# A change to a kernel

A Trainium2 kernel in raw Bass. Each change is traced through the code before it is run; then its result is given, and at the end why.

## The inputs

From the reference program:

~~~python
kernel_name = 'mk_xattn_ffn_d2_seqx_r4_30d0ad'
~~~

The reference program's inputs, by name, type and shape:

~~~text
x: float32 [4, 1024, 256]
ctx_768: float32 [4, 77, 192]
L0_xattn_Wq: float32 [256, 1024]
L0_xattn_Wk: float32 [192, 1024]
L0_xattn_Wv: float32 [192, 1024]
L0_xattn_Wo: float32 [1024, 256]
L0_xattn_bo: float32 [256]
L0_ffn_gate_w: float32 [8, 256]
L0_ffn_W1: float32 [8, 384, 256]
L0_ffn_W2: float32 [8, 256, 192]
L0_ffn_Ws1: float32 [768, 256]
L0_ffn_Ws2: float32 [256, 384]
L1_xattn_Wq: float32 [256, 256]
L1_xattn_bq: float32 [256]
L1_xattn_Wk: float32 [192, 256]
L1_xattn_bk: float32 [256]
L1_xattn_Wv: float32 [192, 256]
L1_xattn_bv: float32 [256]
L1_xattn_Wo: float32 [256, 256]
L1_xattn_bo: float32 [256]
L1_xattn_ln_gamma: float32 [256]
L1_xattn_ln_beta: float32 [256]
L1_ffn_weight: float32 [256, 256]
L1_ffn_bias: float32 [256]
~~~

## The kernel

This version passes the check below. Parts that the changes do not touch are left out, as marked.

~~~python
from contextlib import ExitStack
import concourse.bass as bass
from concourse import mybir
ALU = mybir.AluOpType
ACT = mybir.ActivationFunctionType
AX_X = mybir.AxisListType.X
F32 = mybir.dt.float32
F32R = mybir.dt.float32r
BF16 = mybir.dt.bfloat16
I32 = mybir.dt.int32
ds = bass.ds
P = 128
D = 256
DC = D // P
B, N = 4, 1024
T = B * N
TB = 512
TJ = TB // P
NBLK = T // TB
# ... lines 20 to 29 left out
def layer_norm_stats(dve, x_tile, stats, mean_var, ready_sem):
    for j in range(TJ):
        dve.bn_stats(stats[:, j, :], x_tile(j))
    dve.drain()
    for j in range(TJ):
        last = dve.bn_aggr(mean_var[:, j, :], stats[:, j, :])
    last.then_inc(ready_sem, 1)
def inverse_std(gp, g, rstd, var, eps_sem, eps_count, ready_sem):
    gp.tensor_tensor(rstd[:, :], var, g["eps"][:, :], ALU.add).then_inc(eps_sem, 1)
    gp.wait_ge(eps_sem, eps_count)
    gp.tensor_tensor(rstd[:, :], rstd[:, :], g["minus_half"][:, :], ALU.pow).then_inc(ready_sem, 1)
# ... lines 41 to 56 left out
def attention0_weights(nc, g, w, ctx):
    sb = lambda name, shape, dt: ctx.enter_context(nc.sbuf_tensor(name, shape, dt))
# ... lines 59 to 65 left out
    with ExitStack() as tmp:
        t = lambda name, shape, dt: tmp.enter_context(nc.sbuf_tensor(name, shape, dt))
        sem = lambda name: tmp.enter_context(nc.semaphore(name))
# ... lines 69 to 84 left out
        with nc.Block() as block:
            @block.sync
            def _(sp):
                sp.dma_start(ctxs[:, :, :], w["ctx_768"].rearrange("b k c -> k b c")).then_inc(ctx_in, 16)
                for dst, src, s in ((wks, w["L0_xattn_Wk"], wk_in), (wvs, w["L0_xattn_Wv"], wv_in)):
                    sp.dma_start(dst[:, :, :], src.rearrange("(c p) n -> p c n", p=CP)).then_inc(s, 16)
                sp.dma_start(wqs[:, :, :], w["L0_xattn_Wq"].rearrange("(c p) n -> p c n", p=P)).then_inc(wq_in, 16)
                sp.dma_start(wos[:, :, :], w["L0_xattn_Wo"].rearrange("(c p) n -> p c n", p=P)).then_inc(wo_in, 16)
                sp.dma_start(g["bo0"][:, :], w["L0_xattn_bo"].partition_broadcast(P)).then_inc(bo_in, 16)
                sp.dma_start(g["x"][:, :, :, :], w["x"].rearrange("b (n p j) d -> p (b n) j d", p=P, j=TJ)).then_inc(x_in, 16)
                sp.wait_ge(bo_in, 16)
                sp.wait_ge(x_in, 16)
            @block.gpsimd
            def _(gp):
                gp.memset(g["ident"][:, :], 0.0).then_inc(ident_zero, 1)
                gp.wait_ge(ident_zero, 1)
                gp.affine_select(out=g["ident"][:, :], in_=g["ident"][:, :], compare_op=ALU.not_equal, fill=1.0,
                                 base=0, pattern=[[-1, P]], channel_multiplier=1).then_inc(ident_done, 1)
                gp.memset(g["minus_half"][:, :], -0.5)
                gp.memset(g["half"][:, :], 0.5)
                gp.memset(g["eps"][:, :], LN_EPS)
                for i in range(2):
                    gp.memset(f32(g["kbd"][i][:, :, :]), 0.0)
                    gp.memset(f32(g["vz"][i][:, :]), 0.0)
            @block.scalar
            def _(act):
# ... lines 111 to 117 left out
                for u in range(2, K_USE):
                    act.wait_ge(bank_mm, u + 1)
                    act.activation(g["wqT"][0][:, 2 * (u - 2):2 * (u - 1), :], bank[u][:, :].rearrange("p (a d) -> p a d", a=2),
                                   ACT.Copy, scale=DH0 ** -0.5).then_inc(bank_hi, 1)
# ... lines 122 to 127 left out
            def _(dve):
# ... lines 129 to 136 left out
                for u in range(2, K_USE):
                    dve.wait_ge(bank_hi, u + 1)
                    pair2 = slice(2 * (u - 2), 2 * (u - 1))
                    dve.scalar_tensor_tensor(g["wqT"][1][:, pair2, :], bank[u][:, :].rearrange("p (a d) -> p a d", a=2),
                                             DH0 ** -0.5, f32(g["wqT"][0][:, pair2, :]), ALU.mult, ALU.subtract).then_inc(bank_lo, 1)
# ... lines 142 to 186 left out
def attention0(nc, g):
    with ExitStack() as ctx:
        sb = lambda name, shape, dt: ctx.enter_context(nc.sbuf_tensor(name, shape, dt))
        sem = lambda name: ctx.enter_context(nc.semaphore(name))
# ... lines 191 to 194 left out
        stats, mean_var, rstd = sb("stats0", [P, TJ, 6], F32), sb("mean_var0", [P, TJ, 2], F32), sb("rstd0", [P, TJ], F32)
# ... lines 196 to 231 left out
        def x_tile(b, blk):
            return lambda j: g["x"][:, ds(b * BPB + blk, 1), j, :].rearrange("p a d -> p (a d)")
        with nc.Block() as block:
            @block.gpsimd
            def _(gp):
                def normalize(b, t):
                    for k in range(NB):
                        gp.wait_ge(inv_ready, b * TB_BANKS + t * NB + k + 1)
                        pr = probs_of(t, k)
                        gp.tensor_tensor(pr, pr, row_inv[t % 2][:, heads(k)].unsqueeze(2).to_broadcast([P, BANK_HEADS[k], KEYS]),
                                         ALU.mult).then_inc(prob_ready, 1)
                def block_rstd(b, blk):
                    gp.wait_ge(mv_ready, b * BPB + blk + 1)
# ... lines 245 to 257 left out
                def batch(b, nxt):
# ... lines 259 to 269 left out
            def _(act):
                def diagonals(b, kind):
                    for half in range(2):
                        r, *dst = diagonal(0, half)
                        act.activation(dst[kind], (g["kT"], g["vT"])[kind][r, :, ds(b * KEYS, KEYS)], ACT.Copy).then_inc(bd_hi, 1)
# ... lines 275 to 284 left out
                def exps(b, t, k):
# ... lines 286 to 290 left out
                    for n, h in enumerate(range(BANK_HEAD0[k], BANK_HEAD0[k] + BANK_HEADS[k])):
                        last = act.activation(prob[t % 2][:, h * KEYS:(h + 1) * KEYS],
                                              score[t % 2][k][:, n * KEYS:(n + 1) * KEYS], ACT.Exp,
                                              bias=neg_max[t % 2][:, h:h + 1])
# ... lines 295 to 326 left out
                def batch(b, nxt):
# ... lines 328 to 347 left out
            def _(dve):
# ... lines 349 to 357 left out
                def norm_of(b, blk):
                    dve.wait_ge(rstd_ready, b * BPB + blk + 1)
# ... lines 360 to 371 left out
                def maxima(b, t, k):
                    dve.wait_ge(score_mm, b * TB_BANKS + t * NB + k + 1)
                    dve.tensor_reduce(neg_max[t % 2][:, heads(k)], scores_of(t, k), AX_X, ALU.max, negate=True).then_inc(max_ready, 1)
                def sums(b, t):
                    for k in range(NB):
                        dve.wait_ge(exp_done, b * TB_BANKS + t * NB + k + 1)
                        dve.tensor_reduce(row_sum[:, heads(k)], probs_of(t, k), AX_X, ALU.add).then_inc(sum_done, 1)
# ... lines 379 to 392 left out
                def add_out(b, t):
# ... lines 394 to 397 left out
                    dve.tensor_tensor(x_tile(b, blk)(j), acc[:, 0:D], x_tile(b, blk)(j), ALU.add).then_inc(out_added, 1)
# ... lines 399 to 422 left out
                def batch(b, nxt):
# ... lines 424 to 456 left out
            def _(pe):
# ... lines 458 to 538 left out
                def batch(b, nxt):
# ... lines 540 to 569 left out
def experts_weights(nc, g, w, ctx):
    sb = lambda name, shape, dt: ctx.enter_context(nc.sbuf_tensor(name, shape, dt))
# ... lines 572 to 574 left out
    g["before"] = sb("before", [P, E, E], F32)
    with ExitStack() as tmp:
        t = lambda name, shape, dt: tmp.enter_context(nc.sbuf_tensor(name, shape, dt))
        sem = lambda name: tmp.enter_context(nc.semaphore(name))
# ... lines 579 to 581 left out
        bank = [tmp.enter_context(nc.psum_tensor(f"w1_bank{i}", [P, 512], F32)) for i in range(8)]
# ... lines 583 to 598 left out
        with nc.Block() as block:
# ... lines 600 to 616 left out
            def _(gp):
                gp.memset(g["before"][:, :, :], 1.0).then_inc(ones_done, 1)
                gp.wait_ge(ones_done, 1)
                gp.affine_select(out=g["before"][:, :, :], in_=g["before"][:, :, :], compare_op=ALU.is_gt, fill=0.0,
                                 base=0, pattern=[[1, E], [-1, E]], channel_multiplier=0)
# ... lines 622 to 644 left out
            def _(act):
                for n, use in enumerate(uses):
                    src, hi = moved(use, n, 0)
                    act.wait_ge(bank_mm, n + 1)
                    act.activation(hi, src, ACT.Copy).then_inc(bank_hi, 1)
            @block.vector
            def _(dve):
                for n, use in enumerate(uses):
                    src, hi = moved(use, n, 0)
                    _, lo = moved(use, n, 1)
                    dve.wait_ge(bank_hi, n + 1)
                    dve.tensor_tensor(lo, src, f32(hi), ALU.subtract).then_inc(bank_lo, 1)
def experts(nc, g, scratch):
    with ExitStack() as ctx:
        sb = lambda name, shape, dt: ctx.enter_context(nc.sbuf_tensor(name, shape, dt))
        pb = lambda name: ctx.enter_context(nc.psum_tensor(name, [P, 512], F32))
        xn = sb("xn1", [P, TJ, D], F32)
        xnT = [[sb(f"xnT1_{s}_{i}", [P, DC, TB], F32R) for i in range(2)] for s in range(2)]
        stats, mean_var, rstd = sb("stats1", [P, TJ, 6], F32), sb("mean_var1", [P, TJ, 2], F32), sb("rstd1", [P, TJ], F32)
# ... lines 664 to 672 left out
        py, pg = [pb(f"py{s}") for s in range(2)], [pb(f"pg{s}") for s in range(2)]
        acc = [pb(f"acc1_{s}") for s in range(2)]
        tr, pgate = pb("tr1"), pb("pgate")
        names = ("mv_ready", "eps_done", "rstd_ready", "xn_ready", "tr_mm", "tr_hi", "tr_lo", "gate_mm", "gmax_done", "logit_ready",
# ... lines 677 to 679 left out
        s = {n: ctx.enter_context(nc.semaphore(n + "1")) for n in names}
# ... lines 681 to 724 left out
        def pe_block(pe, n, par, nxt):
            for c in range(HCH):
                if c + 2 < HCH:
                    pe_up(pe, n, par, c + 2)
                elif nxt:
                    pe_up(pe, n + 1, 1 - par, c + 2 - HCH)
                pe_down(pe, n, c)
                if nxt and c in PE_STEPS:
                    pe_next(pe, n + 1, 1 - par, PE_STEPS.index(c))
# ... lines 734 to 747 left out
        def act_block(act, n, par, nxt):
            for c in range(HCH):
                if c + 1 < HCH:
                    act_silu(act, n, par, c + 1)
                elif nxt:
                    act_silu(act, n + 1, 1 - par, 0)
                act.wait_ge(s["hid_done"], HCH * n + c + 1)
                act.activation(hidT[c % 3][0][:, :], hid[c % 3][:, :], ACT.Copy).then_inc(s["hid_hi"], 1)
                if nxt and c in ACT_STEPS:
                    act_next(act, n + 1, 1 - par, ACT_STEPS.index(c))
        def gp_next(gp, n):
            gp.wait_ge(s["mv_ready"], n + 1)
            inverse_std(gp, g, rstd, mean_var[:, :, 1], s["eps_done"], n + 1, s["rstd_ready"])
        def gp_block(gp, n, par, nxt):
            if nxt:
                gp_next(gp, n + 1)
            gp.wait_ge(s["w_all_in"], 4 * 16 * (n + 1))
            for c in range(SHARED, HCH):
                gp.wait_ge(s["silu_done"], HCH * n + c + 1)
                bank = (HCH * par + c) % 2
                gp.tensor_tensor(gated[bank][:, :], gated[bank][:, :], weight_all[:, c - SHARED, :], ALU.mult).then_inc(s["silu_weighted"], 1)
        def x_tile(n):
            return lambda j: g["x"][:, ds(n, 1), j, :].rearrange("p a d -> p (a d)")
        def dve_next(dve, n, par, part):
            if part == 0:
                layer_norm_stats(dve, x_tile(n), stats, mean_var, s["mv_ready"])
            elif part == 1:
                dve.wait_ge(s["rstd_ready"], n + 1)
                for j in range(TJ):
                    last = dve.tensor_scalar(xn[:, j, :], x_tile(n)(j), mean_var[:, j, 0:1], rstd[:, j:j + 1], ALU.subtract, ALU.mult)
# ... lines 778 to 782 left out
            elif part == 2 + DC:
                dve.wait_ge(s["gate_mm"], 2 * (n + 1))
                logits = pgate[:, 0:TJ * E].rearrange("p (j e) -> p j e", e=E)
                dve.tensor_reduce(gmax[:, :], logits, AX_X, ALU.max).then_inc(s["gmax_done"], 1)
# ... lines 787 to 789 left out
            else:
                dve.wait_ge(s["expv_ready"], n + 1)
                dve.tensor_reduce(gsum[:, :], expv[:, :, :], AX_X, ALU.add).then_inc(s["gsum_done"], 1)
# ... lines 793 to 795 left out
                dve.tensor_tensor(route[:, :, :], expv[:, :, :], ginv[:, :].unsqueeze(2).to_broadcast([P, TJ, E]),
                                  ALU.mult).then_inc(s["route_done"], 1)
# ... lines 798 to 803 left out
                dve.tensor_tensor(tie[:, :, :, :], tie[:, :, :, :], g["before"][:, :, :].unsqueeze(1).to_broadcast([P, TJ, E, E]),
                                  ALU.mult).then_inc(s["tied_done"], 1)
# ... lines 806 to 808 left out
                dve.tensor_reduce(rank[:, :, :], above[:, :, :, :], AX_X, ALU.add).then_inc(s["rank_done"], 1)
                dve.wait_ge(s["rank_done"], n + 1)
                dve.scalar_tensor_tensor(weight[:, :, :], rank[:, :, :], float(TOP_K), route[:, :, :], ALU.is_lt, ALU.mult).then_inc(s["weight_ready"], 1)
        def dve_hidden(dve, n, par, c):
# ... lines 813 to 817 left out
            dve.tensor_tensor(hid[c % 3][:, :], py[bank][:, :], gated[bank][:, :], ALU.mult).then_inc(s["hid_done"], 1)
        def dve_block(dve, n, par, nxt):
# ... lines 820 to 829 left out
            for a in range(2):
                xa = g["x"][:, ds(n, 1), 2 * a:2 * a + 2, :].rearrange("p a j d -> p (a j d)")
                last = dve.tensor_tensor(xa, acc[a][:, :], xa, ALU.add)
            last.then_inc(s["acc_free"], 1)
        def sp_next(sp, n, first):
# ... lines 835 to 841 left out
            for dst, e in ((weight_all[:, 0:ROUTED:3, :], 0), (weight_all[0:half, 1:ROUTED:3, :], 0),
                           (weight_all[half:P, 1:ROUTED:3, :], 1), (weight_all[:, 2:ROUTED:3, :], 1)):
                sp.dma_start(dst, row[e].partition_broadcast(dst.shape[0])).then_inc(s["w_all_in"], 16)
        LOOPS = NBLK // 2 - 1
        with nc.Block() as block:
            @block.sync
            def _(sp):
                sp_next(sp, 0, True)
                with sp.Fori(0, LOOPS) as it:
                    for a in range(2):
                        sp_next(sp, 2 * it + a + 1, False)
                sp_next(sp, NBLK - 1, False)
            @block.gpsimd
            def _(gp):
                gp_next(gp, 0)
                with gp.Fori(0, LOOPS) as it:
                    for a in range(2):
                        gp_block(gp, 2 * it + a, a, True)
                gp_block(gp, NBLK - 2, 0, True)
                gp_block(gp, NBLK - 1, 1, False)
            @block.scalar
            def _(act):
                for part in range(len(ACT_STEPS)):
                    act_next(act, 0, 0, part)
                act_silu(act, 0, 0, 0)
                with act.Fori(0, LOOPS) as it:
                    for a in range(2):
                        act_block(act, 2 * it + a, a, True)
                act_block(act, NBLK - 2, 0, True)
                act_block(act, NBLK - 1, 1, False)
            @block.vector
            def _(dve):
                dve.sem_inc(s["acc_free"], 1)
                dve.sem_inc(s["tr_lo"], 1)
                dve.sem_inc(s["wT_ready"], 1)
                for part in range(len(DVE_STEPS)):
                    dve_next(dve, 0, 0, part)
                dve_hidden(dve, 0, 0, 0)
                with dve.Fori(0, LOOPS) as it:
                    for a in range(2):
                        dve_block(dve, 2 * it + a, a, True)
                dve_block(dve, NBLK - 2, 0, True)
                dve_block(dve, NBLK - 1, 1, False)
            @block.tensor
            def _(pe):
                for part in range(len(PE_STEPS)):
                    pe_next(pe, 0, 0, part)
                for c in range(2):
                    pe_up(pe, 0, 0, c)
                with pe.Fori(0, LOOPS) as it:
                    for a in range(2):
                        pe_block(pe, 2 * it + a, a, True)
                pe_block(pe, NBLK - 2, 0, True)
                pe_block(pe, NBLK - 1, 1, False)
# ... lines 896 to 906 left out
def attention1_weights(nc, g, w, ctx):
    sb = lambda name, shape, dt: ctx.enter_context(nc.sbuf_tensor(name, shape, dt))
# ... lines 909 to 911 left out
    g["vbd"] = [sb(f"vbd{i}", [P, B, DC, C3, CMAX, SLOT], F32R) for i in range(2)]
    g["head_rows"] = sb("head_rows", [P, HH, KEYS], F32)
    g["bq1"], g["bo1"], g["gamma"], g["beta"] = (sb(n, [P, D], F32) for n in ("bq1", "bo1", "gamma", "beta"))
    with ExitStack() as tmp:
        t = lambda name, shape, dt: tmp.enter_context(nc.sbuf_tensor(name, shape, dt))
        sem = lambda name: tmp.enter_context(nc.semaphore(name + "3w"))
        ctxs = t("ctxs1", [KEYS, B, CTX], F32)
# ... lines 919 to 923 left out
        k, ksq, v = (t(n, [KEYS, B, D], F32) for n in ("k1", "k1sq", "v1"))
        vh = [t(f"v1_{i}", [KEYS, B, D], F32R) for i in range(2)]
        knorm, kinv = t("knorm", [KEYS, B], F32), t("kinv", [KEYS, B], F32)
# ... lines 927 to 929 left out
        bank = [tmp.enter_context(nc.psum_tensor(f"w3_bank{i}", [P, 512], F32)) for i in range(8)]
# ... lines 931 to 935 left out
        SPREAD = [(b, c) for b in range(B) for c in range(C3)]
# ... lines 937 to 942 left out
        with nc.Block() as block:
            @block.sync
            def _(sp):
                sp.dma_start(ctxs[:, :, :], w["ctx_768"].rearrange("b k c -> k b c")).then_inc(ctx_in, 16)
                for dst, src, p, s in ((wks, w["L1_xattn_Wk"], CP, wk_in), (wvs, w["L1_xattn_Wv"], CP, wv_in),
                                       (wqs, w["L1_xattn_Wq"], P, wq_in), (wos, w["L1_xattn_Wo"], P, wo_in)):
                    sp.dma_start(dst[:, :, :], src.rearrange("(c p) n -> p c n", p=p)).then_inc(s, 16)
                for dst, src in ((bk, w["L1_xattn_bk"]), (bv, w["L1_xattn_bv"])):
                    sp.dma_start(dst[:, :], src.partition_broadcast(P)).then_inc(bias_in, 16)
                rows = ((g["bq1"], w["L1_xattn_bq"]), (g["bo1"], w["L1_xattn_bo"]), (g["gamma"], w["L1_xattn_ln_gamma"]), (g["beta"], w["L1_xattn_ln_beta"]))
                for dst, src in rows:
                    sp.dma_start(dst[:, :], src.partition_broadcast(P)).then_inc(row_in, 16)
                sp.wait_ge(row_in, 16 * len(rows))
            @block.gpsimd
            def _(gp):
                gp.memset(g["head_rows"][:, :, :], 1.0).then_inc(fill, 1)
                gp.memset(row_head[:, :, :], 1.0).then_inc(fill, 1)
                gp.memset(spread_f[:, HALF:], 0.0).then_inc(fill, 1)
                gp.memset(spread_f[:, 0:HALF], 1.0).then_inc(fill, 1)
                n = ones_where(gp, g["head_rows"][:, :, :], ((0, 1, [[-DH3, HH], [0, KEYS]]), (DH3 - 1, -1, [[DH3, HH], [0, KEYS]])), 0)
                n = ones_where(gp, row_head[:, :, :], ((0, 1, [[P, C3], [-KEYS, HH]]), (KEYS - 1, -1, [[-P, C3], [KEYS, HH]])), n)
                n = ones_where(gp, spread_f[:, 0:HALF], ((0, 1, [[0, HH], [-1, KEYS]]), (0, -1, [[0, HH], [1, KEYS]])), n)
                for i in range(2):
                    gp.memset(f32(g["vbd"][i][:, :, :, :, :, :]), 0.0).then_inc(v_zero, 1)
                gp.wait_ge(norm_out, 1)
                gp.tensor_tensor(knorm[:, :], knorm[:, :], g["half"][0:KEYS, 0:B], ALU.pow).then_inc(norm_pow, 1)
# ... lines 969 to 984 left out
            def _(dve):
# ... lines 986 to 993 left out
                for n, (dst, bias, s) in enumerate(((k, bk, k_out), (k, bk, k_out), (v, bv, v_out), (v, bv, v_out))):
                    dve.wait_ge(mm, 2 + n + 1)
                    a = n % 2
                    dve.tensor_tensor(dst[:, 2 * a:2 * a + 2, :], bank[2 + n][0:KEYS, :].rearrange("p (b d) -> p b d", d=D), two(bias),
                                      ALU.add).then_inc(s, 1)
                dve.wait_ge(k_out, 2)
                dve.tensor_tensor(ksq[:, :, :], k[:, :, :], k[:, :, :], ALU.mult).then_inc(sq_out, 1)
                dve.wait_ge(sq_out, 1)
                dve.tensor_reduce(knorm[:, :], ksq[:, :, :], AX_X, ALU.add).then_inc(norm_out, 1)
# ... lines 1003 to 1007 left out
                dve.tensor_tensor(k[:, :, :], k[:, :, :], kinv[:, :].unsqueeze(2).to_broadcast([KEYS, B, D]), ALU.mult).then_inc(kn_out, 1)
# ... lines 1009 to 1015 left out
                for c, (h0, h1) in enumerate(C3_HEADS):
                    dve.tensor_copy(g["vbd"][0][:, :, :, c, 0:h1 - h0, DH3],
                                    row_head[:, c, h0:h1].unsqueeze(1).unsqueeze(1).to_broadcast([P, B, DC, h1 - h0]))
                for n, (b, c) in enumerate(SPREAD):
                    h0, h1 = C3_HEADS[c]
                    dve.wait_ge(mm, 8 + n + 1)
                    for i in range(2):
                        src = bank[n % 8][:, i * D:(i + 1) * D].rearrange("p (f h d) -> p f h d", f=DC, d=DH3)[:, :, h0:h1, :]
                        keep = row_head[:, c, h0:h1].unsqueeze(1).unsqueeze(3).to_broadcast([P, DC, h1 - h0, DH3])
                        last = dve.tensor_tensor(g["vbd"][i][:, b, :, c, 0:h1 - h0, 0:DH3], src, keep, ALU.mult)
                    last.then_inc(vbd_out, 1)
            @block.tensor
            def _(pe):
                pe.wait_ge(ctx_in, 16)
                for c in range(CC):
                    for b in range(B):
# ... lines 1032 to 1044 left out
                for f in range(DC):
                    for b in range(B):
# ... lines 1047 to 1057 left out
def attention1(nc, g):
    with ExitStack() as ctx:
        sb = lambda name, shape, dt: ctx.enter_context(nc.sbuf_tensor(name, shape, dt))
        pb = lambda name: ctx.enter_context(nc.psum_tensor(name, [P, 512], F32))
        kbd = [sb(f"kbd1_{i}", [P, DC, HH, KEYS], F32R) for i in range(2)]
        xn = sb("xn3", [P, TJ, D], F32)
# ... lines 1064 to 1069 stand in the diff
        qT = [[sb(f"qT{s}_{i}", [P, DC, TB], F32R) for i in range(2)] for s in range(2)]
        prob = [sb(f"prob3_{s}", [P, TB], F32) for s in range(PROB_BUFFERS)]
        probT = [[sb(f"probT3_{s}_{i}", [P, TB], F32R) for i in range(2)] for s in range(PROB_BUFFERS)]
        sums, o = sb("sums3", [P, TJ, H3], F32), sb("o3", [P, TJ, D], F32)
        oT = [sb(f"oT{i}", [P, DC, TB], F32R) for i in range(2)]
        y = sb("y3", [P, TJ, D], F32)
        score = [pb(f"score3_{s}") for s in range(2)]
        acc = [pb(f"acc3_{j}") for j in range(TJ)]
# ... lines 1078 to 1084 stand in the diff
        pair = lambda tile, a: tile[:, 2 * a:2 * a + 2, :]
        banked = lambda bank: bank[:, :].rearrange("p (j d) -> p j d", d=D)
        def is_block(n, *blocks):
            return isinstance(n, int) and n in blocks
        def tr_use(n, kind, dc):
            if kind == 0:
                return (0 if is_block(n, 0) else 6 * n - 2) + dc
            if kind == 1:
                return (2 if is_block(n, 0) else 6 * n) + dc
            return 6 * n + (4 if is_block(n, NBLK - 1) else 8) + dc
        def proj_use(n, kind, a):
            if kind == 0:
                return (0 if is_block(n, 0) else 4 * n - 2) + a
            return 4 * n + (2 if is_block(n, NBLK - 1) else 4) + a
# ... lines 1099 to 1103 left out
        def x_tile(n):
            return lambda j: g["x"][:, ds(n, 1), j, :].rearrange("p a d -> p (a d)")
        def x_block(n):
            return g["x"][:, ds(n, 1), :, :].rearrange("p a j d -> p (a j) d")
        def pe_transpose(pe, n, kind, dc, src):
            use = tr_use(n, kind, dc)
            if not is_block(use, 0):
# ... lines 1111 to 1114 left out
        def pe_project(pe, n, kind, a, xT, weight):
            use = proj_use(n, kind, a)
            if not is_block(use, 0):
# ... lines 1118 to 1138 left out
        def pe_back(pe, n, part):
            if part < 2:
                if part == 0:
                    pe.wait_ge(s["o_ready"], n + 2)
# ... lines 1143 to 1145 left out
        def pe_scores(pe, n, par, batch, c):
            f, cc, rows = chunk(c)
            if cc == 0:
                pe.wait_ge(s["kbd_ready"], DC * batch + f + 1)
                pe.wait_ge(s["tr_lo"], tr_use(n, 1, f) + 1)
            if c >= 2 or not is_block(n, 0):
# ... lines 1152 to 1156 left out
        def pe_values(pe, n, par, batch, c):
# ... lines 1158 to 1160 left out
            if c == 0:
                pe.wait_ge(s["o_ready"], n + 1)
            for j in range(TJ):
                out = acc[j][:, (f * HH + h0) * SLOT:(f * HH + h1) * SLOT]
                for q, (i, k) in enumerate(HI_LO_PASSES):
                    v = g["vbd"][k][0:rows, ds(batch, 1), f, cc, 0:h1 - h0, :].rearrange("p a h d -> p (a h d)")
                    last = pe.matmul(out, probT[slot(par, c)][i][0:rows, j * P:(j + 1) * P], v, start=(c == 0 and q == 0),
                                     stop=(c == NC3 - 1 and q == 2), skip_group_check=True)
# ... lines 1169 to 1175 stand in the diff
                elif nxt and c + 1 == NC3:
                    pe_scores(pe, n + 1, 1 - par, next_batch, 0)
                pe_values(pe, n, par, batch, c)
                if nxt and c + 1 == NC3:
                    pe_scores(pe, n + 1, 1 - par, next_batch, 1)
                if prv and c in PE_BACK:
                    pe_back(pe, n - 1, PE_BACK[c])
                if nxt and c in PE_FRONT:
                    pe_front(pe, n + 1, PE_FRONT[c])
# ... lines 1185 to 1192 left out
        def act_exp(act, n, par, c):
            rows = chunk(c)[2]
            act.wait_ge(s["score_mm"], NC3 * n + c + 1)
            if c >= PROB_BUFFERS or not is_block(n, 0):
                act.wait_ge(s["prob_lo"], NC3 * n + c - PROB_BUFFERS + 1)
            act.activation(prob[slot(par, c)][0:rows, :], score[c % 2][0:rows, :], ACT.Exp, scale=DH3 ** -0.5).then_inc(s["exp_done"], 1)
        def act_hi(act, n, par, c):
            rows = chunk(c)[2]
            act.wait_ge(s["exp_done"], NC3 * n + c + 1)
# ... lines 1202 to 1208 stand in the diff
                act_hi(act, n, par, c)
                if prv and c in (1, 2):
                    act_split(act, n - 1, 2, c - 1, oT)
                if nxt and c in (3, 4):
                    act_split(act, n + 1, 0, c - 3, xnT)
                if nxt and c == 6:
# ... lines 1215 to 1222 stand in the diff
        def dve_stats(dve, n):
            layer_norm_stats(dve, x_tile(n), stats, mean_var, s["mv_ready"])
        def dve_normalize(dve, n):
            dve.wait_ge(s["rstd_ready"], n + 1)
            for j in range(TJ):
                last = dve.tensor_scalar(xn[:, j, :], x_tile(n)(j), mean_var[:, j, 0:1], rstd[:, j:j + 1], ALU.subtract, ALU.mult)
# ... lines 1229 to 1232 left out
        def dve_unit_queries(dve, n, par):
# ... lines 1234 to 1238 left out
            for j in range(TJ):
                last = dve.tensor_scalar(qn[:, j, :], qp[par][:, j, :], qinv[:, j:j + 1], None, ALU.mult)
            last.then_inc(s["qn_ready"], 1)
        def dve_keys(dve, batch, f):
            for i in range(2):
                keys = f32(g["k1T"][i][:, f, ds(batch * KEYS, KEYS)]).unsqueeze(1).to_broadcast([P, HH, KEYS])
                last = dve.tensor_tensor(kbd[i][:, f, :, :], keys, g["head_rows"][:, :, :], ALU.mult)
            last.then_inc(s["kbd_ready"], 1)
        def dve_outputs(dve, n):
# ... lines 1248 to 1251 left out
            last.then_inc(s["sums_done"], 1)
            dve.wait_ge(s["sums_done"], n + 1)
            for j in range(TJ):
                last = dve.tensor_tensor(o[:, j, :].rearrange("p (h d) -> p h d", d=DH3), slots[j][:, :, 0:DH3],
                                         sums[:, j, :].unsqueeze(2).to_broadcast([P, H3, DH3]), ALU.mult)
            last.then_inc(s["o_ready"], 1)
# ... lines 1258 to 1262 left out
        def dve_y_stats(dve, n):
            dve.wait_ge(s["proj_out"], proj_use(n, 1, 1) + 1)
            layer_norm_stats(dve, lambda j: y[:, j, :], y_stats, y_mean_var, s["y_mv"])
        def dve_gamma(dve, n):
            dve.wait_ge(s["y_rstd"], n + 1)
            for j in range(TJ):
                last = dve.scalar_tensor_tensor(y[:, j, :], y[:, j, :], y_mean_var[:, j, 0:1], g["gamma"][:, :], ALU.subtract, ALU.mult)
            last.then_inc(s["y_gamma"], 1)
        def dve_update(dve, n):
            dve.wait_ge(s["y_gamma"], n + 1)
# ... lines 1273 to 1279 stand in the diff
                rows = chunk(c)[2]
                dve.wait_ge(s["prob_hi"], NC3 * n + c + 1)
                dve.tensor_tensor(probT[slot(par, c)][1][0:rows, :], prob[slot(par, c)][0:rows, :], f32(probT[slot(par, c)][0][0:rows, :]),
                                  ALU.subtract).then_inc(s["prob_lo"], 1)
                if c == 0 and par == 0:
                    dve_keys(dve, batch, 1)
                if nxt and c == 0:
                    dve_stats(dve, n + 1)
                if prv and c in (1, 2):
# ... lines 1289 to 1294 stand in the diff
                    dve_residual(dve, n - 1, 1 - par, c - 3)
                if nxt and c in (5, 6):
                    dve_queries(dve, n + 1, 1 - par, c - 5)
                if nxt and par == 1 and c == 7:
                    dve_keys(dve, next_batch, 0)
                if prv and c == 5:
                    dve_y_stats(dve, n - 1)
                if prv and c == 6:
                    dve_gamma(dve, n - 1)
                if nxt and c == 7:
                    dve_unit_queries(dve, n + 1, 1 - par)
                if nxt and c in (8, 9):
# ... lines 1307 to 1312 stand in the diff
        def gp_root(gp, n):
            gp.wait_ge(s["ssq_done"], n + 1)
# ... lines 1315 to 1317 left out
        def gp_beta(gp, n):
            gp.wait_ge(s["xn_ready"], n + 1)
            gp.tensor_tensor(x_block(n), x_block(n), four_tiles(g["beta"]), ALU.add).then_inc(s["beta_added"], 1)
# ... lines 1321 to 1342 stand in the diff
                gp_ln(gp, 0)
                gp_root(gp, 0)
# ... lines 1345 to 1351 stand in the diff
                    act_split(act, 0, 0, dc, xnT)
                act_squares(act, 0, 0)
                for dc in range(DC):
                    act_split(act, 0, 1, dc, qT[0])
                act_exp(act, 0, 0, 0)
# ... lines 1357 to 1362 stand in the diff
                dve_stats(dve, 0)
                dve_keys(dve, 0, 0)
# ... lines 1365 to 1371 left out
                    dve_split(dve, 0, 1, dc, qT[0])
                each_block(dve, dve_block)
# ... lines 1374 to 1384 stand in the diff
                    pe_front(pe, 0, part)
                for c in range(2):
                    pe_scores(pe, 0, 0, 0, c)
                each_block(pe, pe_block)
                for part in range(4):
                    pe_back(pe, NBLK - 1, part)
# ... lines 1391 to 1396 left out
def quantize_step(dve, step, q, e, v, scale):
    if step == 0:
        return dve.tensor_scalar(q, v, scale, FP8_MAX, ALU.mult, ALU.min)
    if step == 1:
        return dve.tensor_scalar(e.bitcast(I32), q.bitcast(I32), EXPONENT_BITS, None, ALU.bitwise_and)
    if step == 2:
        return dve.tensor_scalar(e, e, FP8_MIN_NORMAL, ROUND_AT, ALU.max, ALU.mult)
# ... lines 1404 to 1460 stand in the diff
        pb = lambda name: ctx.enter_context(nc.psum_tensor(name, [P, 512], F32))
        ws, we, wq = (sb(n, [P, DC, D], F32) for n in ("ffn_ws", "ffn_we", "ffn_wq"))
        wqT = sb("ffn_wqT", [P, DC, D], BF16)
        bias = sb("ffn_bias", [P, D], F32)
# ... lines 1465 to 1473 left out
        names = ("w_in", "bias_in", "amax_done", "small_mm", "limit_done", "wq_step", "wq_mm",
                 "wqT_out", "q_step", "q_ready", "tr_mm", "qT_out", "mm", "z_out", "x_done", "stored")
        s = {n: ctx.enter_context(nc.semaphore(n + "4")) for n in names}
        with nc.Block() as block:
            @block.sync
            def _(sp):
                sp.dma_start(ws[:, :, :], w["L1_ffn_weight"].rearrange("(c p) d -> p c d", p=P)).then_inc(s["w_in"], 16)
                sp.dma_start(bias[:, :], w["L1_ffn_bias"].partition_broadcast(P)).then_inc(s["bias_in"], 16)
                out_blocks = out.rearrange("b (n p j) d -> p (b n) j d", p=P, j=TJ)
                for n in range(NBLK):
                    sp.wait_ge(s["x_done"], n + 1)
                    sp.dma_start(out_blocks[:, n, :, :], g["x"][:, n, :, :]).then_inc(s["stored"], 16)
                sp.wait_ge(s["stored"], 16 * NBLK)
            @block.vector
            def _(dve):
                dve.tensor_reduce(amax[:, 0:1], g["xf_max"][:, :], AX_X, ALU.max)
                dve.wait_ge(s["w_in"], 16)
                dve.tensor_reduce(amax[:, 1:2], ws[:, :, :].rearrange("p c d -> p (c d)"), AX_X, ALU.max,
                                  apply_absolute_value=True).then_inc(s["amax_done"], 1)
                dve.wait_ge(s["small_mm"], 1)
                dve.tensor_reduce(limit[:, 0:1], small[0:2, 0:P], AX_X, ALU.max).then_inc(s["limit_done"], 1)
# ... lines 1495 to 1499 left out
                dve.tensor_scalar(limit[:, 0:1], limit[:, 0:1], FP8_MAX, FP8_MAX, ALU.mult, ALU.min).then_inc(s["limit_done"], 1)
# ... lines 1501 to 1507 left out
                dve.tensor_tensor(dequant[:, :], scales[:, 2:3], scales[:, 3:4], ALU.mult)
# ... lines 1509 to 1513 left out
                dve.sem_inc(s["q_step"], 1)
                def quantize(n, par, first):
                    xf = g["xf"][:, ds(n, 1), :, :].rearrange("p a j d -> p (a j) d")
                    for step in range(QUANT_STEPS):
# ... lines 1518 to 1521 left out
                        last = quantize_step(dve, step, q[par][:, :, :], e[:, :, :], xf, scales[:, 0:1])
                        last.then_inc(s["q_step"], 1)
                def finish(n, par):
                    for a in range(2):
                        dve.wait_ge(s["mm"], 2 * n + a + 1)
                        for b in range(2):
                            j = 2 * a + b
                            last = dve.scalar_tensor_tensor(z[par][:, j, :], acc[2 * par + a][:, b * D:(b + 1) * D], dequant[:, 0:1], bias[:, :],
                                                            ALU.mult, ALU.add)
                        last.then_inc(s["z_out"], 1)
                for n in range(NBLK + 1):
                    if n < NBLK:
                        quantize(n, n % 2, n == 0)
                    if n >= 1:
                        if n >= 3:
                            dve.wait_ge(s["x_done"], n - 2)
                        finish(n - 1, (n - 1) % 2)
            @block.gpsimd
            def _(gp):
                for n in range(NBLK):
                    gp.wait_ge(s["z_out"], 2 * n + 2)
                    gp.tensor_tensor(g["x"][:, n, :, :], g["x"][:, n, :, :], z[n % 2][:, :, :], ALU.add).then_inc(s["x_done"], 1)
            @block.scalar
            def _(act):
                for c in range(DC):
                    act.wait_ge(s["wq_mm"], c + 1)
                    act.activation(wqT[:, c, :], tr[c][:, 0:D], ACT.Copy).then_inc(s["wqT_out"], 1)
                for n in range(NBLK):
                    if n >= 2:
                        act.wait_ge(s["mm"], 2 * n - 2)
                    for dc in range(DC):
                        act.wait_ge(s["tr_mm"], DC * n + dc + 1)
                        act.activation(qT[n % 2][:, dc, :], tr[dc][:, :], ACT.Copy).then_inc(s["qT_out"], 1)
# ... lines 1555 to 1593 left out
def program(nc, w, out):
    with ExitStack() as ctx:
        g = {}
        sb = lambda name, shape, dt: ctx.enter_context(nc.sbuf_tensor(name, shape, dt))
# ... lines 1598 to 1602 left out
        with ExitStack() as weights0:
            attention0_weights(nc, g, w, weights0)
            attention0(nc, g)
        weight_rows = nc.dram_tensor("weight_rows", (E, TB), F32, kind="Internal").ap()
# ... lines 1607 to 1618 stand in the diff
          'L1_xattn_Wv', 'L1_xattn_bv', 'L1_xattn_Wo', 'L1_xattn_bo', 'L1_xattn_ln_gamma', 'L1_xattn_ln_beta',
          'L1_ffn_weight', 'L1_ffn_bias']
def kernel(**inputs):
# ... lines 1622 to 1626 left out
    for name in INPUTS:
        a = np.ascontiguousarray(inputs[name])
        arrays["in_" + name] = a
        views[name] = nc.dram_tensor("in_" + name, a.shape, mybir.dt.from_np(a.dtype), kind="ExternalInput").ap()
    out = nc.dram_tensor("out", (B, N, D), F32, kind="ExternalOutput").ap()
# ... lines 1632 to 1634 left out
~~~

## The check

Each version is built for the chip and then run in the instruction-level simulator with its race detector on. The run must end, and the outputs must be finite and agree with the reference within bounds. A version can fail by a data race, a semaphore race, a deadlock, NaN or inf, wrong values, a read of memory that it has not written, or a refusal by the build. The simulator fills memory that was never written with NaN and refuses most reads of bytes that still belong to an earlier tile. The race detector takes semaphore waits and drains, with what follows from them, as order. Queue order serves between TensorE's matmuls and transposes, except in the row-tile case below; on another engine it does not order a compute instruction's write after an earlier compute instruction's read, whatever the distance. It also counts as data races, when nothing orders them, two engines on one PSUM bank and 32-partition quadrant, reads included; two matmuls from different row tiles of one tiling mode into one bank and quadrant; and two Pool instructions in which different Q7 cores both read or both write the same 16 partitions, the cores being counted from each operand's start partition. A wait on an engine's compute instruction covers its earlier compute instructions. Most reads of SBUF or PSUM bytes last written under another tensor's name are refused, padding included.

## Change 1, to the kernel above

~~~diff
--- before.py
+++ after.py
@@ -1064,6 +1064,8 @@
         xnT = [sb(f"xnT3_{i}", [P, DC, TB], F32R) for i in range(2)]
         stats, mean_var, rstd = sb("stats3", [P, TJ, 6], F32), sb("mean_var3", [P, TJ, 2], F32), sb("rstd3", [P, TJ], F32)
         y_stats, y_mean_var, y_rstd = sb("stats_y", [P, TJ, 6], F32), sb("mean_var_y", [P, TJ, 2], F32), sb("rstd_y", [P, TJ], F32)
+        f_stats, f_mean_var = sb("stats_f", [P, TJ, 6], F32), sb("mean_var_f", [P, TJ, 2], F32)
+        f_rstd, f_shift = sb("rstd_f", [P, TJ], F32), sb("shift_f", [P, TJ], F32)
         qp, qres = [sb(f"qp{s}", [P, TJ, D], F32) for s in range(2)], [sb(f"qres{s}", [P, TJ, D], F32) for s in range(2)]
         qn, sq = sb("qn", [P, TJ, D], F32), sb("sq", [P, TJ, D], F32)
         qnorm, qinv = sb("qnorm", [P, TJ], F32), sb("qinv", [P, TJ], F32)
@@ -1078,7 +1080,8 @@
         tr, proj = pb("tr3"), pb("proj3")
         names = ("mv_ready", "eps_done", "rstd_ready", "xn_ready", "tr_mm", "tr_hi", "tr_lo", "proj_mm", "proj_out", "ssq_done", "root_done",
                  "norm_done", "qinv_done", "qn_ready", "qres_ready", "kbd_ready", "score_mm", "exp_done", "prob_hi", "prob_lo", "pv_mm",
-                 "sums_done", "o_ready", "y_mv", "y_eps", "y_rstd", "y_gamma", "beta_added")
+                 "sums_done", "o_ready", "y_mv", "y_eps", "y_rstd", "y_gamma", "beta_added",
+                 "f_mv", "f_eps", "f_rstd", "f_shift", "f_seen", "f_ready", "x_done")
         s = {n: ctx.enter_context(nc.semaphore(n + "3")) for n in names}
         two_tiles = lambda ap: ap[:, :].unsqueeze(1).to_broadcast([P, 2, D])
         four_tiles = lambda ap: ap[:, :].unsqueeze(1).to_broadcast([P, TJ, D])
@@ -1169,7 +1172,7 @@
             last.then_inc(s["pv_mm"], 1)
         PE_FRONT = {2: 0, 3: 1, 4: 2, 5: 3, 7: 4, 8: 5}
         PE_BACK = {0: 0, 1: 1, 2: 2, 3: 3}
-        def pe_block(pe, n, par, batch, next_batch, prv, nxt):
+        def pe_block(pe, n, par, batch, next_batch, prv, nxt, prv2):
             for c in range(NC3):
                 if c + 2 < NC3:
                     pe_scores(pe, n, par, batch, c + 2)
@@ -1202,7 +1205,7 @@
             if c >= PROB_BUFFERS or not is_block(n, 0):
                 act.wait_ge(s["pv_mm"], NC3 * n + c - PROB_BUFFERS + 1)
             act.activation(probT[slot(par, c)][0][0:rows, :], prob[slot(par, c)][0:rows, :], ACT.Copy).then_inc(s["prob_hi"], 1)
-        def act_block(act, n, par, batch, next_batch, prv, nxt):
+        def act_block(act, n, par, batch, next_batch, prv, nxt, prv2):
             for c in range(NC3):
                 if c + 1 < NC3:
                     act_exp(act, n, par, c + 1)
@@ -1215,8 +1218,17 @@
                     act_squares(act, n + 1, 1 - par)
                 if nxt and c in (8, 9):
                     act_split(act, n + 1, 1, c - 8, qT[1 - par])
+                if prv2 and c == 4:
+                    act_last_norm(act, n - 2)
             if nxt:
                 act_exp(act, n + 1, 1 - par, 0)
+        def act_last_norm(act, n):
+            act.wait_ge(s["f_shift"], n + 1)
+            act.sem_inc(s["f_seen"], 1)
+            for j in range(TJ):
+                last = act.activation(g["xf"][:, ds(n, 1), j, :].rearrange("p a d -> p (a d)"), x_tile(n)(j), ACT.Identity,
+                                      scale=f_rstd[:, j:j + 1], bias=f_shift[:, j:j + 1])
+            last.then_inc(s["f_ready"], 1)
         def dve_split(dve, n, kind, dc, dst):
             dve.wait_ge(s["tr_hi"], tr_use(n, kind, dc) + 1)
             dve.tensor_tensor(dst[1][:, dc, :], tr[:, :], f32(dst[0][:, dc, :]), ALU.subtract).then_inc(s["tr_lo"], 1)
@@ -1273,7 +1285,9 @@
             dve.wait_ge(s["beta_added"], n + 1)
             for j in range(TJ):
                 last = dve.scalar_tensor_tensor(x_tile(n)(j), y[:, j, :], y_rstd[:, j:j + 1], x_tile(n)(j), ALU.mult, ALU.add)
-        def dve_block(dve, n, par, batch, next_batch, prv, nxt):
+            if is_block(n, NBLK - 1):
+                last.then_inc(s["x_done"], 1)
+        def dve_block(dve, n, par, batch, next_batch, prv, nxt, prv2):
             if prv:
                 dve_outputs(dve, n - 1)
             for c in range(NC3):
@@ -1289,6 +1303,10 @@
                     dve_split(dve, n - 1, 2, c - 1, oT)
                 if nxt and c == 1:
                     dve_normalize(dve, n + 1)
+                if prv2 and c == 2:
+                    dve_last_stats(dve, n - 2)
+                if prv2 and c == 3:
+                    dve_last_shift(dve, n - 2)
                 if nxt and c in (3, 4):
                     dve_split(dve, n + 1, 0, c - 3, xnT)
                 if prv and c in (3, 4):
@@ -1307,6 +1325,17 @@
                     dve_split(dve, n + 1, 1, c - 8, qT[1 - par])
                 if prv and c == 8:
                     dve_update(dve, n - 1)
+                if prv2 and c == 9:
+                    dve_last_max(dve, n - 2)
+        def dve_last_stats(dve, n):
+            layer_norm_stats(dve, x_tile(n), f_stats, f_mean_var, s["f_mv"])
+        def dve_last_shift(dve, n):
+            dve.wait_ge(s["f_rstd"], n + 1)
+            dve.scalar_tensor_tensor(f_shift[:, :], f_mean_var[:, :, 0], -1.0, f_rstd[:, :], ALU.mult, ALU.mult).then_inc(s["f_shift"], 1)
+        def dve_last_max(dve, n):
+            dve.wait_ge(s["f_ready"], n + 1)
+            dve.tensor_reduce(g["xf_max"][:, ds(n, 1)], g["xf"][:, ds(n, 1), :, :].rearrange("p a j d -> p a (j d)"), AX_X, ALU.max,
+                              apply_absolute_value=True)
         def gp_ln(gp, n):
             gp.wait_ge(s["mv_ready"], n + 1)
             inverse_std(gp, g, rstd, mean_var[:, :, 1], s["eps_done"], n + 1, s["rstd_ready"])
@@ -1321,22 +1350,30 @@
         def gp_y(gp, n):
             gp.wait_ge(s["y_mv"], n + 1)
             inverse_std(gp, g, y_rstd, y_mean_var[:, :, 1], s["y_eps"], n + 1, s["y_rstd"])
-        def gp_block(gp, n, par, batch, next_batch, prv, nxt):
+        def gp_last_rstd(gp, n):
+            gp.wait_ge(s["f_mv"], n + 1)
+            inverse_std(gp, g, f_rstd, f_mean_var[:, :, 1], s["f_eps"], n + 1, s["f_rstd"])
+        def gp_block(gp, n, par, batch, next_batch, prv, nxt, prv2):
             if nxt:
                 gp_ln(gp, n + 1)
             if prv:
                 gp_beta(gp, n - 1)
+            if prv2:
+                gp_last_rstd(gp, n - 2)
+            if prv:
                 gp_y(gp, n - 1)
             if nxt:
                 gp_root(gp, n + 1)
                 gp_residual(gp, n + 1, 1 - par)
-        LOOPS = NBLK // 2 - 1
+        LOOPS = (NBLK - 4) // 2
         def each_block(eng, body):
-            body(eng, 0, 0, 0, 0, False, True)
+            body(eng, 0, 0, 0, 0, False, True, False)
+            body(eng, 1, 1, 0, 1, True, True, False)
+            body(eng, 2, 0, 1, 1, True, True, True)
             with eng.Fori(0, LOOPS) as it:
-                body(eng, 2 * it + 1, 1, it, it + 1, True, True)
-                body(eng, 2 * it + 2, 0, it + 1, it + 1, True, True)
-            body(eng, NBLK - 1, 1, B - 1, B - 1, True, False)
+                body(eng, 2 * it + 3, 1, it + 1, it + 2, True, True, True)
+                body(eng, 2 * it + 4, 0, it + 2, it + 2, True, True, True)
+            body(eng, NBLK - 1, 1, B - 1, B - 1, True, False, True)
         with nc.Block() as block:
             @block.gpsimd
             def _(gp):
@@ -1345,7 +1382,9 @@
                 gp_residual(gp, 0, 0)
                 each_block(gp, gp_block)
                 gp_beta(gp, NBLK - 1)
+                gp_last_rstd(gp, NBLK - 2)
                 gp_y(gp, NBLK - 1)
+                gp_last_rstd(gp, NBLK - 1)
             @block.scalar
             def _(act):
                 for dc in range(DC):
@@ -1357,6 +1396,8 @@
                 each_block(act, act_block)
                 for dc in range(DC):
                     act_split(act, NBLK - 1, 2, dc, oT)
+                for n in (NBLK - 2, NBLK - 1):
+                    act_last_norm(act, n)
             @block.vector
             def _(dve):
                 dve.sem_inc(s["o_ready"], 1)
@@ -1374,11 +1415,18 @@
                 dve_outputs(dve, NBLK - 1)
                 for dc in range(DC):
                     dve_split(dve, NBLK - 1, 2, dc, oT)
+                dve_last_stats(dve, NBLK - 2)
+                dve_last_shift(dve, NBLK - 2)
                 for a in range(2):
                     dve_residual(dve, NBLK - 1, 1, a)
                 dve_y_stats(dve, NBLK - 1)
                 dve_gamma(dve, NBLK - 1)
                 dve_update(dve, NBLK - 1)
+                dve.wait_ge(s["x_done"], 1)
+                dve_last_stats(dve, NBLK - 1)
+                dve_last_shift(dve, NBLK - 1)
+                for n in (NBLK - 2, NBLK - 1):
+                    dve_last_max(dve, n)
             @block.tensor
             def _(pe):
                 for part in range(6):
@@ -1404,57 +1452,6 @@
     if step == 3:
         return dve.scalar_tensor_tensor(q, q, -FP8_MAX, e, ALU.max, ALU.add)
     return dve.tensor_tensor(q, q, e, ALU.subtract)
-def last_layer_norm(nc, g):
-    with ExitStack() as ctx:
-        sb = lambda name, shape, dt: ctx.enter_context(nc.sbuf_tensor(name, shape, dt))
-        stats = sb("stats5", [P, TJ, 6], F32)
-        mean_var, rstd, shift = ([sb(f"{n}5_{s}", shape, F32) for s in range(2)]
-                                 for n, shape in (("mean_var", [P, TJ, 2]), ("rstd", [P, TJ]), ("shift", [P, TJ])))
-        names = ("mv_ready", "eps_done", "rstd_ready", "shift_ready", "shift_seen", "xf_ready")
-        s = {n: ctx.enter_context(nc.semaphore(n + "5")) for n in names}
-        def x_tile(n):
-            return lambda j: g["x"][:, ds(n, 1), j, :].rearrange("p a d -> p (a d)")
-        def dve_stats(dve, n, par):
-            layer_norm_stats(dve, x_tile(n), stats, mean_var[par], s["mv_ready"])
-        def dve_shift(dve, n, par):
-            dve.wait_ge(s["rstd_ready"], n + 1)
-            dve.scalar_tensor_tensor(shift[par][:, :], mean_var[par][:, :, 0], -1.0, rstd[par][:, :], ALU.mult, ALU.mult).then_inc(s["shift_ready"], 1)
-        def dve_max(dve, n):
-            dve.wait_ge(s["xf_ready"], n + 1)
-            dve.tensor_reduce(g["xf_max"][:, ds(n, 1)], g["xf"][:, ds(n, 1), :, :].rearrange("p a j d -> p a (j d)"), AX_X, ALU.max,
-                              apply_absolute_value=True)
-        with nc.Block() as block:
-            @block.gpsimd
-            def _(gp):
-                with gp.Fori(0, NBLK // 2) as it:
-                    for a in range(2):
-                        n = 2 * it + a
-                        gp.wait_ge(s["mv_ready"], n + 1)
-                        inverse_std(gp, g, rstd[a], mean_var[a][:, :, 1], s["eps_done"], n + 1, s["rstd_ready"])
-            @block.scalar
-            def _(act):
-                with act.Fori(0, NBLK // 2) as it:
-                    for a in range(2):
-                        n = 2 * it + a
-                        act.wait_ge(s["shift_ready"], n + 1)
-                        act.sem_inc(s["shift_seen"], 1)
-                        for j in range(TJ):
-                            last = act.activation(g["xf"][:, ds(n, 1), j, :].rearrange("p a d -> p (a d)"), x_tile(n)(j), ACT.Identity,
-                                                  scale=rstd[a][:, j:j + 1], bias=shift[a][:, j:j + 1])
-                        last.then_inc(s["xf_ready"], 1)
-            @block.vector
-            def _(dve):
-                dve_stats(dve, 0, 0)
-                def body(n, par, nxt):
-                    dve_shift(dve, n, par)
-                    if nxt:
-                        dve_stats(dve, n + 1, 1 - par)
-                    dve_max(dve, n)
-                with dve.Fori(0, NBLK // 2 - 1) as it:
-                    for a in range(2):
-                        body(2 * it + a, a, True)
-                body(NBLK - 2, 0, True)
-                body(NBLK - 1, 1, False)
 def quantized_ffn(nc, g, w, out):
     with ExitStack() as ctx:
         sb = lambda name, shape, dt: ctx.enter_context(nc.sbuf_tensor(name, shape, dt))
@@ -1607,12 +1604,11 @@
         with ExitStack() as weights1:
             experts_weights(nc, g, w, weights1)
             experts(nc, g, weight_rows)
+        g["xf"] = sb("xf", [P, NBLK, TJ, D], F32)
+        g["xf_max"] = sb("xf_max", [P, NBLK], F32)
         with ExitStack() as weights3:
             attention1_weights(nc, g, w, weights3)
             attention1(nc, g)
-        g["xf"] = sb("xf", [P, NBLK, TJ, D], F32)
-        g["xf_max"] = sb("xf_max", [P, NBLK], F32)
-        last_layer_norm(nc, g)
         quantized_ffn(nc, g, w, out)
 INPUTS = ['x', 'ctx_768', 'L0_xattn_Wq', 'L0_xattn_Wk', 'L0_xattn_Wv', 'L0_xattn_Wo', 'L0_xattn_bo', 'L0_ffn_gate_w',
           'L0_ffn_W1', 'L0_ffn_W2', 'L0_ffn_Ws1', 'L0_ffn_Ws2', 'L1_xattn_Wq', 'L1_xattn_bq', 'L1_xattn_Wk', 'L1_xattn_bk',
~~~

### Trace

**Step 1. The hunks in order.**
- Buffers: adds `f_stats`, `f_mean_var`, `f_rstd`, `f_shift`, one copy each.
- Semaphores: adds seven, `f_mv` to `x_done`.
- `pe_block`, `act_block`: gain `prv2`. ACT runs `act_last_norm(n - 2)` at c = 4.
- `act_last_norm`: reads x, `f_rstd`, `f_shift`; writes `g["xf"]`; increments `f_seen`, `f_ready`.
- `dve_update`: increments `x_done` at block 7 only.
- `dve_block`: stats at c = 2, shift at c = 3, max at c = 9.
- `gp_last_rstd`: sits between `gp_beta` and `gp_y`.
- `each_block`: blocks 0, 1, 2, a loop, then 7.
- Tails: Pool, ACT and DVE each finish norms 6 and 7.
- `last_layer_norm` is removed. It had `mean_var`, `rstd` and `shift` twice.
- `xf` and `xf_max` are allocated before attention 1.

**Step 2. Does the new loop cover the blocks?** T = 4096, NBLK = 8, LOOPS = (8 - 4) // 2 = 2. Trip 0 gives blocks 3 (batch 1, next 2) and 4 (batch 2, next 2). Trip 1 gives 5 (batch 2, next 3) and 6 (batch 3, next 3). Block 7 uses batch 3. Peeled blocks 1 and 2 use batches 0/1 and 1/1. Parities alternate. With integer n = 1, `tr_use(1, 0, 0)` is 6 - 2 = 4 and `proj_use(1, 0, 0)` is 2, so `is_block(use, 0)` is not met by accident. Indices agree.

**Step 3. Can the Pool order deadlock?** In block n, Pool waits for `mv_ready` (DVE c = 0), then `xn_ready` for n - 1 (already produced), then `f_mv` ≥ n - 1 (DVE c = 2), then `y_mv` (DVE c = 5). DVE at c = 1 needs `rstd_ready`, which Pool gives first. At c = 3 it needs `f_rstd`, given after c = 2. `gp_root(n + 1)` comes last and is needed only by the later unit queries. ACT at c = 4 waits for `f_shift`, made at DVE c = 3; the `prob_hi` of chunk 3 that DVE needs was issued by ACT earlier. In the tail, Pool does beta 7, rstd 6, y 7, rstd 7, and DVE does stats 6, shift 6, y stats 7, gamma, update, stats 7. The orders match, with no cycle.

**Step 4. Is x final and visible to the new stats?** `dve_update(n - 2)` runs in block n - 1 at c = 8. `dve_last_stats(n - 2)` runs in block n at c = 2. Between them, `dve_stats(n + 1)` at c = 0 contains `dve.drain()` for n ≤ 6, and `dve_outputs` has `dve.wait_ge(s["sums_done"], n + 1)` on DVE's own later increment for every block including 7. For tail block 6, update 6 is in block 7 at c = 8 and `dve_outputs(NBLK - 1)` waits on `sums_done` 8. For block 7, update 7 increments `x_done` and `dve.wait_ge(s["x_done"], 1)` follows. The reads are ordered. ACT's read of x is covered too, since `f_shift` completes after those updates.

**Step 5. `f_stats` and `f_mean_var` in single copies.** The aggregate of n reads `f_stats` and increments `f_mv`. Pool waits on that, and DVE waits on `f_rstd` before the shift, so the next `bn_stats` write follows the read. Pool's variance read finishes before `f_rstd` rises. The shift's own read of `f_mean_var` is followed by a drain before the next `bn_aggr`. Both are ordered.

**Step 6. `f_rstd` and `f_shift` in single copies, steady state.** Readers of `f_rstd` on engines other than Pool are DVE's shift and ACT's `scale=f_rstd[:, j:j + 1]`; ACT also reads `bias=f_shift[:, j:j + 1]`. The next writers are Pool after `f_mv` and DVE's next shift. In block 2, norm 0 is read by ACT at c = 4 and signalled by `f_ready` = 1. DVE at c = 9 runs `dve.wait_ge(s["f_ready"], n + 1)` with value 1. Only in block 3 at c = 2 do stats 1 raise `f_mv` to 2, so Pool's write of `f_rstd` follows ACT's read. A middle trip, block 5, has max 3 waiting for `f_ready` 4 before stats 4 in block 6. Block 7 ends with max 5 waiting for `f_ready` 6. These trips are ordered by the c = 9 wait.

**Step 7. The same in the tail.** The DVE order is:
- `dve_last_stats(dve, NBLK - 2)`: `f_mv` = 7
- `dve_last_shift(dve, NBLK - 2)`: waits `f_rstd` 7, `f_shift` = 7
- residuals, `dve_y_stats`, `dve_gamma`, `dve_update` for 7, wait `x_done`
- `dve_last_stats(dve, NBLK - 1)`: `f_mv` = 8
- `dve_last_shift(dve, NBLK - 1)`
- only then `for n in (NBLK - 2, NBLK - 1): dve_last_max(dve, n)`, the first wait for `f_ready` ≥ 7.

ACT's norm 6 waits for `f_shift` ≥ 7, then reads both buffers. Does another signal show that its reads are over before they are overwritten? ACT's `act_split(act, NBLK - 1, 2, dc, oT)` comes before norm 6, so signals from it cannot cover later reads. `act.sem_inc(s["f_seen"], 1)` stands before the activations and has no printed waiter. Norm 6's only increment after its reads is `f_ready` = 7. The one ACT work after that is norm 7, which itself needs `f_shift` 8.

Pool's final `gp_last_rstd(gp, NBLK - 1)` waits only for `f_mv` ≥ 8, which DVE raises without having seen `f_ready` 7. It then writes `f_rstd` while ACT's norm 6 may be reading it as scale. DVE's shift 7 waits for `f_rstd` 8, which proves nothing about ACT, and writes `f_shift` against ACT's bias read. Both are write-after-read pairs across engines with no wait. The long residual and y work between is only time.

**Step 8. The removed double buffer.** Formerly `rstd[a]` and `shift[par]` alternated, so block 7 would have used the other copy than block 6. The removal leaves the tail uncovered, while the loop is protected by max at c = 9.

**Step 9. Remaining places.** `xf` (8·4·256·4 = 32 KiB per partition) and `xf_max` are now live with all of attention 1. The total cannot be formed, because several declarations (`PROB_BUFFERS`, the slot sizes, some weight tiles) are left out; SBUF has about 208 KiB usable by the Trainium skill's "SBUF — State Buffer", so a refusal stays possible but unproved. `xf` columns are each written by ACT before `dve_last_max` reads them, after `f_ready`. All eight columns of `xf_max` are written: 0 to 5 in blocks 2 to 7, then 6 and 7. The new operands are fp32 in SBUF of the same forms as in the removed function.

**Step 10. Weighing.** The loop, the ordering of x and the Pool order hold. The tail overwrites `f_rstd` and `f_shift` for block 7 with no order after ACT's reads for block 6, and this lack of order exists on every schedule. Values would probably come out right by timing, but the race detector is expected to report it. Space is the only rival, and it is not shown by the printed lines. The forecast is a data race.

Verdict before the run: it fails with a data race (chance of passing: 5 in 100).

### Result

The version failed with a data race.

~~~text
RaceCondition: Single-core race (core 0)
WRITE(rstd_f) without proper synchronization with prior op READ(rstd_f) which is Activation instruction #1273, but this WRITE is only synchronized with Activation instructions through #1272.
Prior Instruction I-8096 : ACT Activation out=[dt.float32@xf_set+6144:[[8192, 128], [1, 256]]] in=[dt.float32@x_res_set+6144:[[8192, 128], [1, 256]], dt.float32@shift_f_set:[[4, 128], [1, 1]], dt.float32@rstd_f_set:[[4, 128], [1, 1]], 0] func=ActivationFunctionType.Identity 
Current Instruction I-7434 :  PL TensorTensor wait:S[f_mv3]>=8 out=[dt.float32@rstd_f_set:[[4, 128], [1, 4]]] in=[dt.float32@mean_var_f_set+1:[[8, 128], [2, 4]], dt.float32@eps_set:[[4, 128], [1, 4]]] op=AluOpType.add  update:S[f_eps3]++1
~~~

## Trying a fix

Step 7 found it. The WRITE of `rstd_f`, waiting `f_mv3` >= 8, is Pool's `gp_last_rstd(gp, NBLK - 1)`. The READ, Activation #1273 at `xf_set+6144`, is norm 6's first, since 6·4·256 = 6144. `f_mv` must rise to 8 only after `f_ready` 7.

~~~diff
--- before.py
+++ after.py
@@ -1424,8 +1424,8 @@
                 dve_update(dve, NBLK - 1)
                 dve.wait_ge(s["x_done"], 1)
+                dve_last_max(dve, NBLK - 2)
                 dve_last_stats(dve, NBLK - 1)
                 dve_last_shift(dve, NBLK - 1)
-                for n in (NBLK - 2, NBLK - 1):
-                    dve_last_max(dve, n)
+                dve_last_max(dve, NBLK - 1)
             @block.tensor
             def _(pe):
~~~

Max 6 waits for `f_ready` 7 before stats 7 raise `f_mv` to 8, so Pool's `f_rstd` write and DVE's `f_shift` write both follow ACT's reads. No cycle arises: norm 6 needs only `f_shift` 7, already given. Counts and space are unchanged. The reported race lies in the tail, so the loop was passed. What remains is a fault after this point, in norm 7 or the FFN, which the first failure could hide. Chance of passing: 90 in 100.

The patched version passed the check.

The pass confirms the edit; the patched version was not run on a chip. It cures the fault: the DVE's own wait for `f_ready` 7 puts both the raise of `f_mv` to 8 and the `f_shift` write after ACT's reads. It gives up overlap between norm 6 on ACT and stats 7. "`f_mv` must rise to 8 only after `f_ready` 7" is too strong: a Pool wait before `gp_last_rstd(gp, NBLK - 1)` is another place.

## Why change 1 failed

The deciding rule is in the check's statement: only waits, drains and what follows from them order a write after another engine's read. Before the change, alternating copies of `rstd` and `shift` kept block 7 off block 6's buffers.

The Trainium skill's "Trainium Architecture — The Big Picture" calls unsynchronised concurrent access to the same memory a real hazard, so a chip could scale block 6 with block 7's values. The failing version was not run on a chip, so how often this would happen is not shown.

The trace in hindsight. The forecast of a data race was right, and Step 7 decided it. The `f_shift` pair of the same step is likely a second report, not named in the message; the patched version orders it through DVE's own wait for `f_ready` 7. Step 3 has one slip that does not matter to the verdict: it says that `gp_root(n + 1)` comes last in Pool's block, but `gp_residual(gp, n + 1, 1 - par)` follows it. The patched version's pass settles the deadlock doubt for the order it runs. Step 9's space doubt is settled too, since the failing version was built and simulated.

To carry over. When a double-buffered stage is folded into a pipelined loop with single copies, check the peeled tail separately: the wait that frees the buffer in the loop may there come after the next write, as the grouped `dve_last_max` calls do.
